# A change to a kernel

A Trainium2 kernel in raw Bass. Each change is traced through the code before it is run; then its result is given, and at the end why.

## The inputs

From the reference program:

~~~python
kernel_name = 'mk_conv_preact_d4_conv_nchw128_921e75'
~~~

The reference program's inputs, by name, type and shape:

~~~text
x: float32 [4, 128, 128, 128]
L0_conv_ln_w: float32 [128]
L0_conv_ln_b: float32 [128]
L0_conv_W_in: float32 [512, 128]
L0_conv_conv_w: float32 [256, 4]
L0_conv_conv_b: float32 [256]
L0_conv_W_xproj: float32 [40, 256]
L0_conv_W_dt: float32 [256, 8]
L0_conv_b_dt: float32 [256]
L0_conv_A_log: float32 [256, 16]
L0_conv_D: float32 [256]
L0_conv_W_out: float32 [128, 256]
L1_conv_w_kg: float32 [36, 32, 3, 3]
L1_conv_b_kg: float32 [36]
L1_conv_w_pw: float32 [128, 32, 1, 1]
L1_conv_b_pw: float32 [128]
L2_conv_weight: float32 [8, 128, 128, 3, 3]
L2_conv_bias_e: float32 [8, 128]
L2_conv_fc_w: float32 [8, 128]
L2_conv_fc_b: float32 [8]
L2_conv_se_w1: float32 [16, 128]
L2_conv_se_w2: float32 [128, 16]
L3_conv_weight: float32 [128, 128, 3, 3]
L3_conv_conv_bias: float32 [128]
L3_conv_bias: float32 [1]
~~~

## The kernel

This version passes the check below. Parts that the changes do not touch are left out, as marked.

~~~python
from contextlib import ExitStack
import numpy as np
import concourse.bass as bass
from concourse import mybir
from concourse.bass import ds
F32 = mybir.dt.float32
F32R = mybir.dt.float32r
ALU = mybir.AluOpType
ACT = mybir.ActivationFunctionType
BATCH, C, H, W = 4, 128, 128, 128
ROWS = 4
T = ROWS * W
TILES = H // ROWS
HALVES = 2
DS = 16
TAPS = 9
KERNELS = 4 * TAPS
MODES = 16
RING = 2
DEEP = 4
LEAD = 3
BC_BANKS = 3
PADW = W + 2
LN_EXP = "natural_log_exp_and_others"
EXP_TANH = "exp_and_others"
def shape_tables():
# ... lines 27 to 30 left out
    state_sel = np.zeros((C, 2 * DS))
    for n in range(2 * DS):
        state_sel[32 + n, n] = state_sel[64 + n, n] = 1.0
    tap_sel = np.zeros((C, TAPS, C))
    for k in range(TAPS):
        for m in range(C):
            tap_sel[m // 32 * TAPS + k, k, m] = tap_sel[64 + m // 32 * TAPS + k, k, m] = 1.0
    shift_sel = np.zeros((C, 3, C))
    for kx in range(3):
        for m in range(KERNELS):
# ... lines 41 to 62 left out
                tb[j, r, fy, 0, r], tb[j, r, fy, 1, r] = np.cos(ph) / (H * W), -np.sin(ph) / (H * W)
    return {
        "t_square": np.stack([eye, eye - mean, mean, group], 1).reshape(C, 4 * C),
        "t_state_sel": state_sel, "t_tap_sel": tap_sel.reshape(C, TAPS * C),
        "t_shift_sel": shift_sel.reshape(C, 3 * C),
        "t_fw": fw.reshape(W, 32), "t_fh": fh.reshape(H, 64), "t_rot": rot.reshape(1, -1),
        "t_ta": ta.reshape(C, TILES * 32), "t_tb": tb.reshape(C, T),
    }
def build(nc, io, out):
    ctx = ExitStack()
    with ctx:
        def sb(name, shape, dt=F32):
            return ctx.enter_context(nc.sbuf_tensor(name, shape, dt))
        def sem(name):
            return ctx.enter_context(nc.semaphore(name))
        xres = sb("xres", [C, (H + 2) * W])
        square = sb("square", [C, 4 * C])
        ident, center, meanmat, groupmat = (square[:, C * k:C * (k + 1)] for k in range(4))
        state_sel = sb("state_sel", [C, 2 * DS], F32R)
        tap_sel = sb("tap_sel", [C, TAPS, C], F32R)
        hl = [sb(f"hl{p}", [C, T], F32R) for p in range(2)]
        w_in = sb("w_in", [C, 4 * C])
        w_x = sb("w_x", [C, HALVES, C])
# ... lines 86 to 103 left out
        ones = sb("ones", [C, HALVES])
        ones2 = ones[:, :].unsqueeze(2)
        stats = sb("stats", [C, TILES, 6])
        ARENA = 2048 + 27660 + 1024
        arena = sb("arena", [C, ARENA])
        at = [0]
        def take(n, k=None):
            a = arena[:, at[0]:at[0] + n]
            at[0] += n
            assert at[0] <= ARENA
            return a
        def halves(n=T):
            return take(HALVES * n).rearrange("p (h t) -> p h t", h=HALVES)
        xin, tmp_z, tmp_u, du, yd = halves(T + 3), halves(), halves(), halves(), halves()
        g_tile, sq, rs = tmp_u[:, 0, :], tmp_u[:, 1, :], tmp_u[:, 0, :]
        xn, dts = take(T), take(T)
        u, zs, delta = ([halves() for _ in range(2)] for _ in range(3))
        dA, dBu, hst, prod = ([halves() for _ in range(DEEP)] for _ in range(4))
        b_sb = [take(T) for _ in range(DEEP)]
        at[0] = 0
        w2 = take(TAPS * C).rearrange("p (k o) -> p k o", k=TAPS)
        w3 = take(TAPS * C).rearrange("p (k o) -> p k o", k=TAPS)
        se_w1, se_w2 = take(C), take(C)
# ... lines 127 to 129 left out
        win = [take(6 * PADW).rearrange("p (r w) -> p r w", r=6) for _ in range(2)]
# ... lines 131 to 144 left out
        ta = [take(32) for _ in range(2)]
        low = [take(C) for _ in range(2)]
        out_buf = [sum_pool, sum_dve]
        bank = [ctx.enter_context(nc.psum_tensor(f"bank{k}", [C, T], F32)) for k in range(8)]
        work0, work1 = bank[0], bank[1]
        b_ps, c_ps, y_ps = bank[2:4], bank[4:6], bank[6:8]
        o_ps = bank[1:4] + bank[6:7]
        names = """weights_in tables_in late_in prep_pool prep_dve prep_pe prep_act
# ... lines 153 to 155 left out
            dt_ready v_done abs_done exp_done sp_ready delta_ready du_ready
            bbc_ready bs_ready dbu_ready da_ready scan_ready st_saved cbc_ready prod_ready prod_used
            y_ready yz_ready proj_ready x0_upd
            win1 bycol_ps bycol_ready kern_ready kh_ready kl_ready bc_ready prod1_ready addp_done
            sump_ready pw_ready x1_upd
            avg_ready se1_ps se1_ready se2_ps seexp_ready seadd_ready se_ready seb_ready
            win2 conv2_ready gated_ready x2_upd
            g3_ready rowt_ps rowt_ready dftw_ps dftw_ready dftt_ps dftt_ready spec_ps
            xt_ready rot1_done rot2_done o_ps o_ready ta_ready low_ps low_ready
            win3 conv3_ready out_ready pads_done""".split()
        S = {n: sem(n) for n in names}
        x_in = [sem(f"x_in{k}") for k in range(8)]
        stored = [sem(f"stored{p}") for p in range(2)]
        def px(i, rows=ROWS, up=0):
            return xres[:, ds(W * (1 - up) + T * i, rows * W)]
        def pairs(eng, tile):
            tile(0, 0, 0, 2)
            tile(1, 1, 1, 2)
            with eng.Fori(1, TILES // 2 - 1) as k:
                tile(2 * k, 0, 2, 2)
                tile(2 * k + 1, 1, 2, 2)
            tile(TILES - 2, 0, 2, 1)
            tile(TILES - 1, 1, 2, 0)
        loads = [
# ... lines 180 to 184 left out
            (conv_b, io["conv_b"]), (dt_b, io["b_dt"]), (d_skip, io["d"]),
            (b_kg[0:36, :], io["b_kg"]), (b_kg[64:100, :], io["b_kg"]), (b_pw, io["b_pw"]),
            (b_e, io["b_e"]), (b_l3, io["b_l3"]), (b_one, io["b_one"].partition_broadcast(C)),
            (arena[:, 0:TAPS * C], io["t_tap_sel"]), (arena[:, 2048:2048 + 2 * DS], io["t_state_sel"]),
        ]
        for g in range(4):
            lo = 32 * g
# ... lines 192 to 198 left out
        def _(sp):
            for name in ("bs_ready", "prod_ready", "dftw_ready",
                         "x1_upd"):
                sp.sem_inc(S[name], RING)
            for name in ("scan_ready", "prod_used", "st_saved", "dbu_ready"):
                sp.sem_inc(S[name], DEEP)
            sp.sem_inc(S["prod1_ready"], BC_BANKS)
            for p in range(2):
                sp.sem_inc(stored[p], 16)
            sp.wait_ge(S["prep_pool"], 5)
            for dst, src in loads:
                sp.dma_start(dst, src).then_inc(S["weights_in"], 16)
            with sp.Fori(0, BATCH) as b:
                for p in range(2):
                    sp.wait_ge(stored[p], 16 * (TILES // 2) * b + 16)
                for k in range(8):
                    sp.dma_start(xres[:, W + 2048 * k:W + 2048 * (k + 1)],
                                 io["x"][ds(b, 1), :, 2048 * k:2048 * (k + 1)].rearrange("b c t -> (b c) t")
                                 ).then_inc(x_in[k], 16)
                sp.wait_ge(S["x0_upd"], TILES * (b + 1))
                for dst, src in ((w2, io["w2"]), (w3, io["w3"]), (se_w1, io["se_w1"]), (se_w2, io["se_w2"]),
                                 (tab_a, io["t_ta"]), (tab_b, io["t_tb"]), (fw, io["t_fw"]), (fh, io["t_fh"]),
                                 (rot, io["t_rot"].partition_broadcast(C))):
                    sp.dma_start(dst, src).then_inc(S["late_in"], 16)
                def store(i, p, seen, left):
                    sp.wait_ge(S["out_ready"], TILES * b + i + 1)
                    sp.dma_start(out[ds(b, 1), :, ds(T * i, T)].rearrange("b c t -> (b c) t"),
                                 out_buf[p]).then_inc(stored[p], 16)
                pairs(sp, store)
            for p in range(2):
                sp.wait_ge(stored[p], 16 * (TILES // 2) * BATCH + 16)
        @block.tensor
        def _(pe):
            def mm(dst, lhs, rhs, start=True, stop=True):
                return pe.matmul(dst, lhs, rhs, start=start, stop=stop)
# ... lines 234 to 238 left out
            with pe.Fori(0, BATCH) as b:
                def group_norm(layer):
                    s = 4 * b + layer + 1
                    pe.wait_ge(S["mv_ready"], s)
                    mm(work0[:, 0:1], groupmat, mv[:, 0:1]).then_inc(S["gmean_ps"], 1)
                    pe.wait_ge(S["gvar_ready"], s)
                    mm(work1[:, 0:1], groupmat, gvar).then_inc(S["gvar_ps"], 1)
                group_norm(0)
                def front(t, step, first=False):
                    if step == 11:
                        pe.wait_ge(S["g_ready"], t + 1)
                        if not first:
                            pe.wait_ge(S["v_done"], 2 * t)
                        mm(work1[:, :], center, g_tile).then_inc(S["cen_ready"], 1)
                    if step == 13:
                        pe.wait_ge(S["sq_ready"], t + 1)
                        mm(work0[:, :], meanmat, sq).then_inc(S["var_ready"], 1)
# ... lines 256 to 279 left out
                def post(t, i, left):
                    if left:
                        pe.wait_ge(S["z_evac"], 2 * t + 6)
                    pe.wait_ge(S["yz_ready"], t + 1)
                    mm(work1[:, :], w_out[:, 0, :], yd[:, 0, :], stop=False)
                    mm(work1[:, :], w_out[:, 1, :], yd[:, 1, :], start=False, stop=False)
                    mm(work1[:, :], ident, px(i), start=False).then_inc(S["proj_ready"], 1)
                def bcast_b(t, r, n):
                    q = DS * t + n
                    if n == 0:
                        pe.wait_ge(S["l_ready"], t + 1)
                    pe.wait_ge(S["bs_ready"], q + 1)
                    mm(b_ps[n % 2][:, :], state_sel[:, n:n + 1].broadcast_to([C, C]), hl[r][:, :]).then_inc(S["bbc_ready"], 1)
                def bcast_c(t, r, n):
                    q = DS * t + n
                    pe.wait_ge(S["prod_ready"], q + 1)
                    mm(c_ps[n % 2][:, :], state_sel[:, DS + n:DS + n + 1].broadcast_to([C, C]), hl[r][:, :]).then_inc(S["cbc_ready"], 1)
                def skip_u(t, r, seen):
                    if seen:
                        pe.wait_ge(S["y_ready"], t)
                    for h in range(HALVES):
                        mm(y_ps[h][:, :], w_skip[:, h, :], u[r][:, h, :], stop=False)
                def sum_y(t, n):
                    q = DS * t + n
                    pe.wait_ge(S["prod_ready"], q + 1 + RING)
                    for h in range(HALVES):
                        m = mm(y_ps[h][:, :], ident, prod[n % DEEP][:, h, :], start=False, stop=(n == DS - 1))
                    m.then_inc(S["prod_used"], 1)
# ... lines 308 to 345 left out
                def by_columns(t, p, ky):
                    if ky == 0:
                        pe.wait_ge(S["win1"], t + 1)
                    m = mm(bank[2][:, :].rearrange("p (r w) -> p r w", r=ROWS), w_kg[:, ky, :],
                           win[p][:, ky:ky + ROWS, 1:W + 1], start=(ky == 0), stop=(ky == 2))
                    if ky == 2:
                        m.then_inc(S["bycol_ps"], 1)
                def join_columns(t, kx):
                    if kx == 0:
                        pe.wait_ge(S["bycol_ready"], t + 1)
                    m = mm(bank[3][:, :].rearrange("p (r w) -> p r w", r=ROWS), shift_sel[:, kx, :],
                           by_column[:, :, kx:kx + W], start=(kx == 0), stop=(kx == 2))
                    if kx == 2:
                        m.then_inc(S["kern_ready"], 1)
                def pointwise(t, p):
                    pe.wait_ge(S["x1_upd"], t + 1)
                    mm(bank[p][:, :], w_pw[:, :], prods[p][:, TAPS - 1, :], stop=False)
                    pe.wait_ge(S["sump_ready"], t + 1)
                    mm(bank[p][:, :], w_pw[:, :], prods[p][:, 0, :], start=False).then_inc(S["pw_ready"], 1)
                for ky in range(3):
                    by_columns(t0, 0, ky)
                for kx in range(3):
                    join_columns(t0, kx)
                def tile1(i, p, seen, left):
                    t = TILES * b + i
                    for k in range(TAPS):
                        if k == 0:
                            pe.wait_ge(S["kl_ready"], t + 1)
                        pe.wait_ge(S["prod1_ready"], TAPS * t + k + 1)
                        mm(bank[4 + k % BC_BANKS][:, :], tap_sel[:, k, :], hl[p][:, :]).then_inc(S["bc_ready"], 1)
                        if left and 2 <= k < 5:
                            by_columns(t + 1, 1 - p, k - 2)
                        if left and k >= 6:
                            join_columns(t + 1, k - 6)
                    if seen:
                        pointwise(t - 1, 1 - p)
                pairs(pe, tile1)
                pe.wait_ge(S["prod1_ready"], TAPS * (t0 + TILES) + BC_BANKS)
                pointwise(t0 + TILES - 1, 1)
                group_norm(2)
                pe.wait_ge(S["late_in"], 16 * 9 * (b + 1))
                pe.wait_ge(S["avg_ready"], b + 1)
                mm(work0[:, 0:1], se_w1, avg).then_inc(S["se1_ps"], 1)
                pe.wait_ge(S["se1_ready"], b + 1)
                mm(work1[:, 0:1], se_w2, se_mid).then_inc(S["se2_ps"], 1)
                def conv(dst, w, p, k, stop):
                    return mm(dst[:, :].rearrange("p (r w) -> p r w", r=ROWS), w[:, k, :],
                              win[p][:, k // 3:k // 3 + ROWS, k % 3:k % 3 + W], start=(k == 0), stop=stop)
                def tile2(i, p, seen, left):
                    t = TILES * b + i
                    pe.wait_ge(S["win2"], t + 1)
                    if seen == 2:
                        pe.wait_ge(S["gated_ready"], t - 1)
                    for k in range(TAPS):
                        m = conv(bank[2 + p], w2, p, k, k == TAPS - 1)
                    m.then_inc(S["conv2_ready"], 1)
                pairs(pe, tile2)
                group_norm(3)
                def spectrum(i, p, seen, left):
                    t = TILES * b + i
                    pe.wait_ge(S["g3_ready"], t + 1)
                    if seen == 2:
                        pe.wait_ge(S["rowt_ready"], t - 1)
                    for r in range(ROWS):
                        m = pe.transpose(bank[2 + p][:, W * r:W * (r + 1)], g_norm[p][:, W * r:W * (r + 1)], ident)
                    m.then_inc(S["rowt_ps"], 1)
                    if seen:
                        dft_rows(t - 1, 1 - p)
                    if not left:
                        dft_rows(t, p)
                def dft_rows(t, p):
                    pe.wait_ge(S["rowt_ready"], t + 1)
                    pe.wait_ge(S["dftw_ready"], t + 1)
                    for r in range(ROWS):
                        m = mm(bank[4 + p][:, 32 * r:32 * (r + 1)], row_t[p][:, W * r:W * (r + 1)], fw)
                    m.then_inc(S["dftw_ps"], 1)
# ... lines 422 to 432 left out
                    m = mm(work0[:, 32 * fy:32 * (fy + 1)], dft_wt[:, 2 * fy + 1, :], fh[:, 32:64], start=False)
                m.then_inc(S["spec_ps"], 1)
                def conv3(t, p):
                    pe.wait_ge(S["win3"], t + 1)
                    for k in range(TAPS):
                        conv(bank[4 + p], w3, p, k, False)
                conv3(t0, 0)
                conv3(t0 + 1, 1)
                for k in range(TAPS):
# ... lines 442 to 446 left out
                def low_rows(t, p):
                    pe.wait_ge(S["ta_ready"], t + 1)
                    for j in range(4):
                        m = mm(bank[6 + p][32 * j:32 * (j + 1), 0:C], ta[p], o_t[:, j, :])
                    m.then_inc(S["low_ps"], 1)
                pe.wait_ge(S["o_ready"], b + 1)
                low_rows(t0, 0)
                def tile3(i, p, seen, left):
                    t = TILES * b + i
                    if seen == 2:
                        pe.wait_ge(S["out_ready"], t - 1)
                        conv3(t, p)
                    if left:
                        low_rows(t + 1, 1 - p)
                    pe.wait_ge(S["low_ready"], t + 1)
                    mm(bank[4 + p][:, :], low[p], tab_b, start=False).then_inc(S["conv3_ready"], 1)
                pairs(pe, tile3)
        @block.scalar
        def _(act):
# ... lines 466 to 468 left out
            with act.Fori(0, BATCH) as b:
                def group_norm(layer):
                    s = 4 * b + layer + 1
                    act.wait_ge(S["gvar_ps"], s)
                    act.activation(glog, work1[:, 0:1], ACT.Ln, bias=eps_gn).then_inc(S["glog_ready"], 1)
                    act.wait_ge(S["glog_ready"], s)
                    act.activation(grstd, glog, ACT.Exp, scale=-0.5).then_inc(S["grstd_ready"], 1)
                act.preload_act_table_set(LN_EXP)
                group_norm(0)
                def front(t, step):
                    if step == 12:
                        act.wait_ge(S["cen_ready"], t + 1)
                        act.activation(sq, work1[:, :], ACT.Square).then_inc(S["sq_ready"], 1)
                    if step == 14:
                        act.wait_ge(S["var_ready"], t + 1)
                        act.activation(rs, work0[:, :], ACT.Ln, bias=eps_gn).then_inc(S["lnv_ready"], 1)
                        act.wait_ge(S["lnv_ready"], t + 1)
                        act.activation(rs, rs, ACT.Exp, scale=-0.5).then_inc(S["rs_ready"], 1)
# ... lines 487 to 533 left out
                def copy_y(t, seen):
                    act.wait_ge(S["prod_used"], DS * (t + 1) + DEEP)
                    if seen:
                        act.wait_ge(S["proj_ready"], t)
                    for h in range(HALVES):
                        a = act.activation(yd[:, h, :], y_ps[h][:, :], ACT.Copy)
                    a.then_inc(S["y_ready"], 1)
                def update(t, i):
                    act.wait_ge(S["proj_ready"], t + 1)
                    act.activation(px(i), work1[:, :], ACT.Copy).then_inc(S["x0_upd"], 1)
                def copy_b(t, n):
                    q = DS * t + n
                    act.wait_ge(S["bbc_ready"], q + 1)
                    act.wait_ge(S["dbu_ready"], q + 1)
                    act.activation(b_sb[n % DEEP], b_ps[n % 2][:, :], ACT.Copy).then_inc(S["bs_ready"], 1)
                def decay(t, r, n):
                    q = DS * t + n
                    if n == 0:
                        act.wait_ge(S["delta_ready"], t + 1)
                    act.wait_ge(S["scan_ready"], q + 1)
                    for h in range(HALVES):
                        a = act.activation(dA[n % DEEP][:, h, :], delta[r][:, h, :], ACT.Exp,
                                           scale=a_neg[:, h, n:n + 1])
                    a.then_inc(S["da_ready"], 1)
# ... lines 558 to 592 left out
                def head(t, p):
                    act.wait_ge(S["bycol_ps"], t + 1)
                    act.activation(by_column[:, :, 1:W + 1], bank[2][:, :].rearrange("p (r w) -> p r w", r=ROWS),
                                   ACT.Copy).then_inc(S["bycol_ready"], 1)
                    act.wait_ge(S["kern_ready"], t + 1)
                    act.activation(hl[p][:, :], bank[3][:, :], ACT.Identity, bias=b_kg).then_inc(S["kh_ready"], 1)
                head(t0, 0)
                def tile1(i, p, seen, left):
                    if left:
                        head(TILES * b + i + 1, 1 - p)
                pairs(act, tile1)
                group_norm(2)
                act.wait_ge(S["se1_ps"], b + 1)
                act.activation(se_mid, work0[:, 0:1], ACT.Relu).then_inc(S["se1_ready"], 1)
                act.wait_ge(S["se2_ps"], b + 1)
                act.activation(se_exp, work1[:, 0:1], ACT.Exp, scale=-1.0).then_inc(S["seexp_ready"], 1)
                act.wait_ge(S["seb_ready"], b + 1)
                def tile2(i, p, seen, left):
                    t = TILES * b + i
                    act.wait_ge(S["conv2_ready"], t + 1)
                    if seen == 2:
                        act.wait_ge(S["x2_upd"], t - 1)
                    act.activation(gated[p], bank[2 + p][:, :], ACT.Identity, scale=se,
                                   bias=se_b).then_inc(S["gated_ready"], 1)
                pairs(act, tile2)
                group_norm(3)
                def spectrum(i, p, seen, left):
                    t = TILES * b + i
                    act.wait_ge(S["rowt_ps"], t + 1)
                    if seen == 2:
                        act.wait_ge(S["dftw_ps"], t - 1)
                    act.activation(row_t[p], bank[2 + p][:, :], ACT.Copy).then_inc(S["rowt_ready"], 1)
                pairs(act, spectrum)
                for j in range(8):
                    act.wait_ge(S["dftt_ps"], 8 * b + j + 1)
                    act.activation(dft_wt[:, 4 * j:4 * (j + 1), :],
                                   bank[2 + j % 2][:, :].rearrange("p (f c) -> p f c", f=4),
                                   ACT.Copy).then_inc(S["dftt_ready"], 1)
                act.wait_ge(S["o_ps"], b + 1)
                for j in range(4):
                    a = act.activation(o_t[:, j, :], o_ps[j][:, 0:C], ACT.Copy)
                a.then_inc(S["o_ready"], 1)
                def tile3(i, p, seen, left):
                    t = TILES * b + i
                    act.wait_ge(S["low_ps"], t + 1)
                    if seen == 2:
                        act.wait_ge(S["conv3_ready"], t - 1)
                    act.activation(low[p], bank[6 + p][:, 0:C], ACT.Copy).then_inc(S["low_ready"], 1)
                pairs(act, tile3)
        @block.gpsimd
        def _(pool):
            for m in (w_x[:, :, :], w_dt[:, :, :], w_kg[:, :, :], w_pw[:, :]):
# ... lines 645 to 647 left out
            with pool.Fori(0, BATCH) as b:
                def step_size(t, r):
                    pool.wait_ge(S["sp_ready"], t + 1)
                    pool.tensor_tensor(delta[r], delta[r], tmp_z, ALU.add).then_inc(S["delta_ready"], 1)
                def input_gain(t, r, start=False):
                    pool.wait_ge(S["delta_ready"], t + 1)
                    if not start:
                        pool.wait_ge(S["dbu_ready"], DS * t + DEEP)
                    pool.tensor_tensor(du, delta[r], u[r], ALU.mult).then_inc(S["du_ready"], 1)
                def drive(t, n):
                    q = DS * t + n
                    if n == 0:
                        pool.wait_ge(S["du_ready"], t + 1)
                    pool.wait_ge(S["bs_ready"], q + 1 + RING)
                    pool.wait_ge(S["scan_ready"], q + 1)
                    pool.tensor_tensor(dBu[n % DEEP], du, b_sb[n % DEEP].unsqueeze(1).broadcast_to([C, HALVES, T]),
                                       ALU.mult).then_inc(S["dbu_ready"], 1)
                def save(t, n):
                    pool.wait_ge(S["scan_ready"], DS * t + n + 1 + DEEP)
                    pool.tensor_tensor(state[:, :, n:n + 1], hst[n % DEEP][:, :, T - 1:T], ones2,
                                       ALU.mult).then_inc(S["st_saved"], 1)
                def gate(t, r):
                    pool.wait_ge(S["y_ready"], t + 1)
                    pool.wait_ge(S["zs_ready"], t + 1)
                    pool.tensor_tensor(yd, yd, zs[r], ALU.mult).then_inc(S["yz_ready"], 1)
# ... lines 673 to 694 left out
                def tile1(i, p, seen, left):
                    t = TILES * b + i
                    pr = prods[p]
                    for half in range(2):
                        pool.wait_ge(S["prod1_ready"], TAPS * t + 4 * (half + 1) + BC_BANKS)
                        lo = 4 * half
                        pool.tensor_tensor(pr[:, lo:lo + 2, :], pr[:, lo:lo + 2, :], pr[:, lo + 2:lo + 4, :],
                                           ALU.add).then_inc(S["addp_done"], 1)
                    pool.wait_ge(S["addp_done"], 3 * t + 2)
                    pool.tensor_tensor(pr[:, 0:2, :], pr[:, 0:2, :], pr[:, 4:6, :],
                                       ALU.add).then_inc(S["addp_done"], 1)
                    pool.wait_ge(S["addp_done"], 3 * t + 3)
                    pool.tensor_tensor(pr[:, 0, :], pr[:, 0, :], pr[:, 1, :], ALU.add).then_inc(S["sump_ready"], 1)
                pairs(pool, tile1)
                pool.wait_ge(S["late_in"], 16 * 9 * (b + 1))
                pool.wait_ge(S["o_ready"], b + 1)
                def tile3(i, p, seen, left):
                    t = TILES * b + i
                    if seen == 2:
                        pool.wait_ge(S["low_ps"], t - 1)
                    pool.tensor_tensor(ta[p], tab_a[:, ds(32 * i, 32)], ones[:, 0:1].broadcast_to([C, 32]),
                                       ALU.mult).then_inc(S["ta_ready"], 1)
                pairs(pool, tile3)
        @block.vector
        def _(dve):
            done = S["prep_dve"]
            dve.wait_ge(S["weights_in"], loaded)
            dve.wait_ge(S["prep_pe"], 1)
            dve.tensor_copy(tap_sel[:, :, :], arena[:, 0:TAPS * C].rearrange("p (k m) -> p k m", k=TAPS))
            dve.tensor_copy(state_sel[:, :], arena[:, 2048:2048 + 2 * DS])
            dve.memset(eps_gn, 1e-5)
            for h in range(HALVES):
                dve.tensor_scalar(w_skip[:, h, :], ident, d_skip[:, h:h + 1], None, ALU.mult)
# ... lines 728 to 732 left out
            dve.tensor_scalar(conv_b, conv_b, 0.5, None, ALU.mult)
            dve.tensor_scalar(conv_w[:, :, :], conv_w[:, :, :], 0.5, None, ALU.mult).then_inc(done, 1)
            dve.wait_ge(done, 1)
            dve.tensor_tensor(conv_b3, conv_w[:, :, 3:4].squeeze(2), bias_in[:, 0:2], ALU.mult).then_inc(done, 1)
            dve.wait_ge(done, 2)
            dve.tensor_tensor(conv_b3, conv_b3, conv_b, ALU.add).then_inc(done, 1)
            dve.wait_ge(S["prep_act"], 1)
            dve.tensor_scalar(a_neg[:, :, :], a_neg[:, :, :], -1.0, None, ALU.mult).then_inc(done, 1)
            dve.wait_ge(done, 4)
            with dve.Fori(0, BATCH) as b:
                def tile_stats(i):
                    dve.bn_stats(stats[:, ds(i, 1), :].rearrange("p a s -> p (a s)"), px(i)).then_inc(S["stats_done"], 1)
                def group_norm(layer):
                    s = 4 * b + layer + 1
                    dve.wait_ge(S["stats_done"], TILES * s)
                    dve.memset(spare, 0.0)
                    dve.bn_aggr(mv, stats[:, :, :].rearrange("p t s -> p (t s)")).then_inc(S["mv_ready"], 1)
                    dve.wait_ge(S["mv_ready"], s)
                    dve.wait_ge(S["gmean_ps"], s)
                    dve.tensor_copy(gmean, work0[:, 0:1]).then_inc(S["gmean_ready"], 1)
                    dve.wait_ge(S["gmean_ready"], 2 * s - 1)
                    dve.tensor_tensor(dmean, mv[:, 0:1], gmean, ALU.subtract).then_inc(S["gmean_ready"], 1)
                    dve.wait_ge(S["gmean_ready"], 2 * s)
                    dve.scalar_tensor_tensor(out=gvar, in0=dmean, scalar=dmean, in1=mv[:, 1:2], op0=ALU.mult,
                                             op1=ALU.add).then_inc(S["gvar_ready"], 1)
                    dve.wait_ge(S["grstd_ready"], s)
                def normalise(dst, src):
                    return dve.tensor_scalar(dst, src, gmean, grstd, ALU.subtract, ALU.mult)
                def window(i, p, counter):
                    normalise(win[p][:, :, 1:W + 1],
                              px(i, 6, 1).rearrange("p (r w) -> p r w", r=6)).then_inc(S[counter], 1)
                def pad_rows(layer):
                    for r in (0, H + 1):
                        dve.tensor_scalar(xres[:, W * r:W * (r + 1)], ident, 0.0, gmean, ALU.mult,
                                          ALU.add).then_inc(S["pads_done"], 1)
                    dve.wait_ge(S["pads_done"], 6 * b + 2 * layer)
# ... lines 769 to 773 left out
                def taps(t, r, k):
                    for h in range(HALVES):
                        if k < 2:
                            dve.wait_ge(S["tap_done"], 6 * t + 2 * (2 - k) - 1 + h)
                        dve.scalar_tensor_tensor(out=u[r][:, h, :], in0=xin[:, h, k:k + T],
                                                 scalar=conv_w[:, h, k:k + 1], in1=u[r][:, h, :],
                                                 op0=ALU.mult, op1=ALU.add).then_inc(S["tap_done"], 1)
                def front(t, i, step, first=False):
                    if step == 10:
                        if not first:
                            dve.wait_ge(S["u_ready"], t)
                        normalise(g_tile, px(i)).then_inc(S["g_ready"], 1)
                    if step == 15:
                        dve.wait_ge(S["rs_ready"], t + 1)
                        dve.tensor_tensor(xn, work1[:, :], rs, ALU.mult).then_inc(S["xn_ready"], 1)
# ... lines 789 to 807 left out
                def post(t, i, r, step):
                    if step == 8:
                        dve.wait_ge(S["x0_upd"], t + 1)
                        tile_stats(i)
                def scan(t, n, start):
                    q = DS * t + n
                    dve.wait_ge(S["da_ready"], q + 1)
                    dve.wait_ge(S["dbu_ready"], q + 1 + DEEP)
                    dve.wait_ge(S["st_saved"], q + 1)
                    if not start:
                        dve.wait_ge(S["prod_ready"], q - 1)
                    for h in range(HALVES):
                        a = dve.tensor_tensor_scan(hst[n % DEEP][:, h, :], dA[n % DEEP][:, h, :], dBu[n % DEEP][:, h, :],
                                                   0.0 if start else state[:, h, n:n + 1], ALU.mult, ALU.add)
                    a.then_inc(S["scan_ready"], 1)
                def read_out(t, n):
                    q = DS * t + n
                    dve.wait_ge(S["scan_ready"], q + 1 + DEEP)
                    dve.wait_ge(S["cbc_ready"], q + 1)
                    dve.wait_ge(S["prod_used"], q + 1)
                    dve.tensor_tensor(prod[n % DEEP], hst[n % DEEP], c_ps[n % 2][:, :].unsqueeze(1).broadcast_to(
                        [C, HALVES, T]), ALU.mult).then_inc(S["prod_ready"], 1)
# ... lines 830 to 860 left out
                def rest(t, p):
                    dve.wait_ge(S["kh_ready"], t + 1)
                    dve.scalar_tensor_tensor(out=hl[p][64:128, :], in0=bank[3][64:128, :],
                                             scalar=b_kg[64:128, :], in1=hl[p][64:128, :].bitcast(F32),
                                             op0=ALU.add, op1=ALU.subtract).then_inc(S["kl_ready"], 1)
                def update1(t, i, p):
                    dve.wait_ge(S["pw_ready"], t + 1)
                    dve.scalar_tensor_tensor(out=px(i), in0=bank[p][:, :], scalar=b_pw, in1=px(i),
                                             op0=ALU.add, op1=ALU.add).then_inc(S["x1_upd"], 1)
                def stats1(t, i):
                    dve.wait_ge(S["x1_upd"], t + 1 + RING)
                    tile_stats(i)
                window(0, 0, "win1")
                rest(t0, 0)
                def tile1(i, p, seen, left):
                    t = TILES * b + i
                    if left:
                        dve.wait_ge(S["prod1_ready"], TAPS * t + BC_BANKS)
                        window(i + 1, 1 - p, "win1")
                    if seen == 2:
                        dve.wait_ge(S["pw_ready"], t - 1)
                    for k in range(TAPS):
                        dve.wait_ge(S["bc_ready"], TAPS * t + k + 1)
                        dve.tensor_tensor(prods[p][:, k, :].rearrange("p (r w) -> p r w", r=ROWS),
                                          bank[4 + k % BC_BANKS][:, :].rearrange("p (r w) -> p r w", r=ROWS),
                                          win[p][:, k // 3:k // 3 + ROWS, k % 3:k % 3 + W],
                                          ALU.mult).then_inc(S["prod1_ready"], 1)
                        if k == 2 and seen == 2:
                            update1(t - 2, i - 2, p)
                        if k == 5 and seen == 2:
                            stats1(t - 2, i - 2)
                    if left:
                        rest(t + 1, 1 - p)
                pairs(dve, tile1)
                for back_to in (2, 1):
                    i = TILES - back_to
                    update1(t0 + i, i, i % 2)
                    stats1(t0 + i, i)
# ... lines 899 to 901 left out
                dve.wait_ge(S["seexp_ready"], b + 1)
                dve.tensor_scalar(se, se_exp, 1.0, None, ALU.add).then_inc(S["seadd_ready"], 1)
                dve.wait_ge(S["seadd_ready"], b + 1)
                dve.reciprocal(se, se).then_inc(S["se_ready"], 1)
                dve.wait_ge(S["se_ready"], b + 1)
                dve.tensor_tensor(se_b, b_e, se, ALU.mult).then_inc(S["seb_ready"], 1)
                def update2(t, i, p):
                    dve.wait_ge(S["gated_ready"], t + 1)
                    dve.tensor_tensor(px(i), gated[p], px(i), ALU.add).then_inc(S["x2_upd"], 1)
                    dve.wait_ge(S["x2_upd"], t + 1)
                    tile_stats(i)
                window(0, 0, "win2")
                def tile2(i, p, seen, left):
                    t = TILES * b + i
                    if left:
                        if seen:
                            dve.wait_ge(S["conv2_ready"], t)
                        window(i + 1, 1 - p, "win2")
                    if seen:
                        dve.wait_ge(S["win2"], t + (2 if left else 1))
                        update2(t - 1, i - 1, 1 - p)
                pairs(dve, tile2)
                update2(t0 + TILES - 1, TILES - 1, 1)
                group_norm(3)
                pad_rows(3)
                def spectrum(i, p, seen, left):
                    t = TILES * b + i
                    if left:
                        if seen:
                            dve.wait_ge(S["rowt_ps"], t)
                        normalise(g_norm[1 - p], px(i + 1)).then_inc(S["g3_ready"], 1)
                    if seen:
                        keep_rows(t - 1, i - 1, 1 - p)
                    if not left:
                        keep_rows(t, i, p)
                def keep_rows(t, i, p):
                    dve.wait_ge(S["dftw_ps"], t + 1)
                    dve.tensor_copy(dft_w[:, ds(ROWS * i, ROWS), :],
                                    bank[4 + p][:, 0:32 * ROWS].rearrange("p (h f) -> p h f", h=ROWS)
                                    ).then_inc(S["dftw_ready"], 1)
                normalise(g_norm[0], px(0)).then_inc(S["g3_ready"], 1)
                pairs(dve, spectrum)
                window(0, 0, "win3")
                window(1, 1, "win3")
                def rotate(dst, src, axis, k):
                    cos, sin = (rot[:, T * (2 * axis + a):T * (2 * axis + a + 1)] for a in range(2))
                    x4, s4, r4 = (v.rearrange("p (y r x) -> p y r x", y=MODES, r=2) for v in (src, sin, rot_tmp))
                    q = (TAPS - 1) * b + k
                    for r in range(2):
                        a = dve.tensor_tensor(r4[:, :, r, :], x4[:, :, 1 - r, :], s4[:, :, r, :], ALU.mult)
                    dve.tensor_tensor(dst, src, cos, ALU.mult).then_inc(S["rot1_done"], 1)
                    dve.wait_ge(S["rot1_done"], q)
                    dve.tensor_tensor(dst, dst, rot_tmp, ALU.add).then_inc(S["xt_ready"], 1)
                dve.wait_ge(S["spec_ps"], b + 1)
                dve.tensor_copy(x_tap[:, 0, :], work0[:, :]).then_inc(S["xt_ready"], 1)
# ... lines 957 to 960 left out
                def store_tile(t, i, p):
                    dve.wait_ge(S["conv3_ready"], t + 1)
                    dve.wait_ge(stored[p], 8 * (t - p) + 16)
                    dve.scalar_tensor_tensor(out=out_buf[p], in0=bank[4 + p][:, :], scalar=b_l3, in1=px(i),
                                             op0=ALU.add, op1=ALU.add).then_inc(S["out_ready"], 1)
                def tile3(i, p, seen, left):
                    t = TILES * b + i
                    if left and seen:
                        dve.wait_ge(S["conv3_ready"], t)
                        window(i + 1, 1 - p, "win3")
                    if seen:
                        store_tile(t - 1, i - 1, 1 - p)
                pairs(dve, tile3)
                store_tile(t0 + TILES - 1, TILES - 1, 1)
_SHAPE = (BATCH, C, H, W)
def kernel(**inputs):
# ... lines 977 to 979 left out
    def halves(a):
        return a.reshape(HALVES, C, -1).transpose(1, 0, 2)
    def column(a):
        return a.reshape(-1, 1)
    def taps(a):
        return a.reshape(a.shape[0], a.shape[1], TAPS).transpose(1, 2, 0)
# ... lines 986 to 996 left out
        "w2": taps(x["L2_conv_weight"][0]), "b_e": column(x["L2_conv_bias_e"][0]),
        "se_w1": np.pad(x["L2_conv_se_w1"].T, ((0, 0), (0, C - 16))),
        "se_w2": np.pad(x["L2_conv_se_w2"].T, ((0, C - 16), (0, 0))),
        "w3": taps(x["L3_conv_weight"]), "b_l3": column(x["L3_conv_conv_bias"]),
# ... lines 1001 to 1005 left out
    io = {k[3:]: nc.dram_tensor(k, v.shape, F32, kind="ExternalInput").ap() for k, v in arrays.items()}
    out = nc.dram_tensor("out", (BATCH, C, H * W), F32, kind="ExternalOutput").ap()
# ... lines 1008 to 1011 left out
~~~

## The check

Each version is built for the chip and then run in the instruction-level simulator with its race detector on. The run must end, and the outputs must be finite and agree with the reference within bounds. A version can fail by a data race, a semaphore race, a deadlock, NaN or inf, wrong values, a read of memory that it has not written, or a refusal by the build. The simulator fills memory that was never written with NaN and refuses most reads of bytes that still belong to an earlier tile. The race detector takes semaphore waits and drains, with what follows from them, as order. Queue order serves between TensorE's matmuls and transposes, except in the row-tile case below; on another engine it does not order a compute instruction's write after an earlier compute instruction's read, whatever the distance. It also counts as data races, when nothing orders them, two engines on one PSUM bank and 32-partition quadrant, reads included; two matmuls from different row tiles of one tiling mode into one bank and quadrant; and two Pool instructions in which different Q7 cores both read or both write the same 16 partitions, the cores being counted from each operand's start partition. A wait on an engine's compute instruction covers its earlier compute instructions. Most reads of SBUF or PSUM bytes last written under another tensor's name are refused, padding included.

## Change 1, to the kernel above

~~~diff
--- before.py
+++ after.py
@@ -31,10 +31,9 @@
     state_sel = np.zeros((C, 2 * DS))
     for n in range(2 * DS):
         state_sel[32 + n, n] = state_sel[64 + n, n] = 1.0
-    tap_sel = np.zeros((C, TAPS, C))
-    for k in range(TAPS):
-        for m in range(C):
-            tap_sel[m // 32 * TAPS + k, k, m] = tap_sel[64 + m // 32 * TAPS + k, k, m] = 1.0
+    kernel_sel = np.zeros((C, KERNELS))
+    for m in range(KERNELS):
+        kernel_sel[m, m] = kernel_sel[64 + m, m] = 1.0
     shift_sel = np.zeros((C, 3, C))
     for kx in range(3):
         for m in range(KERNELS):
@@ -63,7 +62,7 @@
                 tb[j, r, fy, 0, r], tb[j, r, fy, 1, r] = np.cos(ph) / (H * W), -np.sin(ph) / (H * W)
     return {
         "t_square": np.stack([eye, eye - mean, mean, group], 1).reshape(C, 4 * C),
-        "t_state_sel": state_sel, "t_tap_sel": tap_sel.reshape(C, TAPS * C),
+        "t_state_sel": state_sel, "t_kernel_sel": kernel_sel,
         "t_shift_sel": shift_sel.reshape(C, 3 * C),
         "t_fw": fw.reshape(W, 32), "t_fh": fh.reshape(H, 64), "t_rot": rot.reshape(1, -1),
         "t_ta": ta.reshape(C, TILES * 32), "t_tb": tb.reshape(C, T),
@@ -79,7 +78,7 @@
         square = sb("square", [C, 4 * C])
         ident, center, meanmat, groupmat = (square[:, C * k:C * (k + 1)] for k in range(4))
         state_sel = sb("state_sel", [C, 2 * DS], F32R)
-        tap_sel = sb("tap_sel", [C, TAPS, C], F32R)
+        kernel_sel = sb("kernel_sel", [C, KERNELS], F32R)
         hl = [sb(f"hl{p}", [C, T], F32R) for p in range(2)]
         w_in = sb("w_in", [C, 4 * C])
         w_x = sb("w_x", [C, HALVES, C])
@@ -104,14 +103,15 @@
         ones = sb("ones", [C, HALVES])
         ones2 = ones[:, :].unsqueeze(2)
         stats = sb("stats", [C, TILES, 6])
-        ARENA = 2048 + 27660 + 1024
-        arena = sb("arena", [C, ARENA])
-        at = [0]
-        def take(n, k=None):
-            a = arena[:, at[0]:at[0] + n]
-            at[0] += n
-            assert at[0] <= ARENA
-            return a
+        def carve(tensor):
+            at = [0]
+            def take(n):
+                at[0] += n
+                assert at[0] <= tensor.shape[1]
+                return tensor[:, at[0] - n:at[0]]
+            return take
+        with nc.sbuf_tensor("arena0", [C, 30732], F32) as arena0:
+            take = carve(arena0)
         def halves(n=T):
             return take(HALVES * n).rearrange("p (h t) -> p h t", h=HALVES)
         xin, tmp_z, tmp_u, du, yd = halves(T + 3), halves(), halves(), halves(), halves()
@@ -120,7 +120,8 @@
         u, zs, delta = ([halves() for _ in range(2)] for _ in range(3))
         dA, dBu, hst, prod = ([halves() for _ in range(DEEP)] for _ in range(4))
         b_sb = [take(T) for _ in range(DEEP)]
-        at[0] = 0
+        arena = sb("arena", [C, 24760])
+        take = carve(arena)
         w2 = take(TAPS * C).rearrange("p (k o) -> p k o", k=TAPS)
         w3 = take(TAPS * C).rearrange("p (k o) -> p k o", k=TAPS)
         se_w1, se_w2 = take(C), take(C)
@@ -145,6 +146,8 @@
         ta = [take(32) for _ in range(2)]
         low = [take(C) for _ in range(2)]
         out_buf = [sum_pool, sum_dve]
+        w_hl = [sb(f"w_hl{k}", [C, TAPS, C], F32R) for k in range(2)]
+        win_hl = [[sb(f"win_hl{p}{k}", [C, 6, PADW], F32R) for k in range(2)] for p in range(2)]
         bank = [ctx.enter_context(nc.psum_tensor(f"bank{k}", [C, T], F32)) for k in range(8)]
         work0, work1 = bank[0], bank[1]
         b_ps, c_ps, y_ps = bank[2:4], bank[4:6], bank[6:8]
@@ -159,10 +162,10 @@
             win1 bycol_ps bycol_ready kern_ready kh_ready kl_ready bc_ready prod1_ready addp_done
             sump_ready pw_ready x1_upd
             avg_ready se1_ps se1_ready se2_ps seexp_ready seadd_ready se_ready seb_ready
-            win2 conv2_ready gated_ready x2_upd
+            w_rounded w_split win2 rounded2 split2 conv2_ready gated_ready x2_upd
             g3_ready rowt_ps rowt_ready dftw_ps dftw_ready dftt_ps dftt_ready spec_ps
             xt_ready rot1_done rot2_done o_ps o_ready ta_ready low_ps low_ready
-            win3 conv3_ready out_ready pads_done""".split()
+            win3 rounded3 split3 conv3_ready out_ready pads_done""".split()
         S = {n: sem(n) for n in names}
         x_in = [sem(f"x_in{k}") for k in range(8)]
         stored = [sem(f"stored{p}") for p in range(2)]
@@ -185,7 +188,7 @@
             (conv_b, io["conv_b"]), (dt_b, io["b_dt"]), (d_skip, io["d"]),
             (b_kg[0:36, :], io["b_kg"]), (b_kg[64:100, :], io["b_kg"]), (b_pw, io["b_pw"]),
             (b_e, io["b_e"]), (b_l3, io["b_l3"]), (b_one, io["b_one"].partition_broadcast(C)),
-            (arena[:, 0:TAPS * C], io["t_tap_sel"]), (arena[:, 2048:2048 + 2 * DS], io["t_state_sel"]),
+            (arena[:, 0:KERNELS], io["t_kernel_sel"]), (arena[:, C:C + 2 * DS], io["t_state_sel"]),
         ]
         for g in range(4):
             lo = 32 * g
@@ -372,7 +375,8 @@
                         if k == 0:
                             pe.wait_ge(S["kl_ready"], t + 1)
                         pe.wait_ge(S["prod1_ready"], TAPS * t + k + 1)
-                        mm(bank[4 + k % BC_BANKS][:, :], tap_sel[:, k, :], hl[p][:, :]).then_inc(S["bc_ready"], 1)
+                        sel = kernel_sel[:, :].rearrange("p (g k) -> p g k", g=4)[:, :, k:k + 1]
+                        mm(bank[4 + k % BC_BANKS][:, :], sel.broadcast_to([C, 4, 32]), hl[p][:, :]).then_inc(S["bc_ready"], 1)
                         if left and 2 <= k < 5:
                             by_columns(t + 1, 1 - p, k - 2)
                         if left and k >= 6:
@@ -388,17 +392,20 @@
                 mm(work0[:, 0:1], se_w1, avg).then_inc(S["se1_ps"], 1)
                 pe.wait_ge(S["se1_ready"], b + 1)
                 mm(work1[:, 0:1], se_w2, se_mid).then_inc(S["se2_ps"], 1)
-                def conv(dst, w, p, k, stop):
-                    return mm(dst[:, :].rearrange("p (r w) -> p r w", r=ROWS), w[:, k, :],
-                              win[p][:, k // 3:k // 3 + ROWS, k % 3:k % 3 + W], start=(k == 0), stop=stop)
+                def conv(dst, p, stop):
+                    for k in range(TAPS):
+                        for w_part, x_part in ((0, 0), (0, 1), (1, 0)):
+                            m = mm(dst[:, :].rearrange("p (r w) -> p r w", r=ROWS), w_hl[w_part][:, k, :],
+                                   win_hl[p][x_part][:, k // 3:k // 3 + ROWS, k % 3:k % 3 + W],
+                                   start=(k == 0 and w_part == x_part), stop=(stop and k == TAPS - 1 and w_part == 1))
+                    return m
+                pe.wait_ge(S["w_split"], 2 * b + 1)
                 def tile2(i, p, seen, left):
                     t = TILES * b + i
-                    pe.wait_ge(S["win2"], t + 1)
+                    pe.wait_ge(S["split2"], t + 1)
                     if seen == 2:
                         pe.wait_ge(S["gated_ready"], t - 1)
-                    for k in range(TAPS):
-                        m = conv(bank[2 + p], w2, p, k, k == TAPS - 1)
-                    m.then_inc(S["conv2_ready"], 1)
+                    conv(bank[2 + p], p, True).then_inc(S["conv2_ready"], 1)
                 pairs(pe, tile2)
                 group_norm(3)
                 def spectrum(i, p, seen, left):
@@ -433,9 +440,9 @@
                     m = mm(work0[:, 32 * fy:32 * (fy + 1)], dft_wt[:, 2 * fy + 1, :], fh[:, 32:64], start=False)
                 m.then_inc(S["spec_ps"], 1)
                 def conv3(t, p):
-                    pe.wait_ge(S["win3"], t + 1)
-                    for k in range(TAPS):
-                        conv(bank[4 + p], w3, p, k, False)
+                    pe.wait_ge(S["split3"], t + 1)
+                    conv(bank[4 + p], p, False)
+                pe.wait_ge(S["w_split"], 2 * b + 2)
                 conv3(t0, 0)
                 conv3(t0 + 1, 1)
                 for k in range(TAPS):
@@ -601,14 +608,26 @@
                     if left:
                         head(TILES * b + i + 1, 1 - p)
                 pairs(act, tile1)
+                def round_weights(w):
+                    act.activation(w_hl[0][:, :, :], w, ACT.Copy).then_inc(S["w_rounded"], 1)
+                def round_window(t, p, layer):
+                    act.wait_ge(S[f"win{layer}"], t + 1)
+                    act.activation(win_hl[p][0][:, :, :], win[p], ACT.Copy).then_inc(S[f"rounded{layer}"], 1)
+                act.wait_ge(S["late_in"], 16 * 9 * (b + 1))
+                round_weights(w2)
                 group_norm(2)
                 act.wait_ge(S["se1_ps"], b + 1)
                 act.activation(se_mid, work0[:, 0:1], ACT.Relu).then_inc(S["se1_ready"], 1)
                 act.wait_ge(S["se2_ps"], b + 1)
                 act.activation(se_exp, work1[:, 0:1], ACT.Exp, scale=-1.0).then_inc(S["seexp_ready"], 1)
                 act.wait_ge(S["seb_ready"], b + 1)
+                round_window(t0, 0, 2)
                 def tile2(i, p, seen, left):
                     t = TILES * b + i
+                    if left:
+                        if seen:
+                            act.wait_ge(S["conv2_ready"], t)
+                        round_window(t + 1, 1 - p, 2)
                     act.wait_ge(S["conv2_ready"], t + 1)
                     if seen == 2:
                         act.wait_ge(S["x2_upd"], t - 1)
@@ -623,11 +642,14 @@
                         act.wait_ge(S["dftw_ps"], t - 1)
                     act.activation(row_t[p], bank[2 + p][:, :], ACT.Copy).then_inc(S["rowt_ready"], 1)
                 pairs(act, spectrum)
+                round_weights(w3)
                 for j in range(8):
                     act.wait_ge(S["dftt_ps"], 8 * b + j + 1)
                     act.activation(dft_wt[:, 4 * j:4 * (j + 1), :],
                                    bank[2 + j % 2][:, :].rearrange("p (f c) -> p f c", f=4),
                                    ACT.Copy).then_inc(S["dftt_ready"], 1)
+                for p in range(2):
+                    round_window(t0 + p, p, 3)
                 act.wait_ge(S["o_ps"], b + 1)
                 for j in range(4):
                     a = act.activation(o_t[:, j, :], o_ps[j][:, 0:C], ACT.Copy)
@@ -638,6 +660,9 @@
                     if seen == 2:
                         act.wait_ge(S["conv3_ready"], t - 1)
                     act.activation(low[p], bank[6 + p][:, 0:C], ACT.Copy).then_inc(S["low_ready"], 1)
+                    if left and seen:
+                        act.wait_ge(S["conv3_ready"], t)
+                        round_window(t + 1, 1 - p, 3)
                 pairs(act, tile3)
         @block.gpsimd
         def _(pool):
@@ -720,8 +745,8 @@
             done = S["prep_dve"]
             dve.wait_ge(S["weights_in"], loaded)
             dve.wait_ge(S["prep_pe"], 1)
-            dve.tensor_copy(tap_sel[:, :, :], arena[:, 0:TAPS * C].rearrange("p (k m) -> p k m", k=TAPS))
-            dve.tensor_copy(state_sel[:, :], arena[:, 2048:2048 + 2 * DS])
+            dve.tensor_copy(kernel_sel[:, :], arena[:, 0:KERNELS])
+            dve.tensor_copy(state_sel[:, :], arena[:, C:C + 2 * DS])
             dve.memset(eps_gn, 1e-5)
             for h in range(HALVES):
                 dve.tensor_scalar(w_skip[:, h, :], ident, d_skip[:, h:h + 1], None, ALU.mult)
@@ -892,6 +917,15 @@
                     if left:
                         rest(t + 1, 1 - p)
                 pairs(dve, tile1)
+                def split_weights(w, k):
+                    dve.wait_ge(S["w_rounded"], 2 * b + k)
+                    dve.tensor_tensor(w_hl[1][:, :, :], w, w_hl[0][:, :, :].bitcast(F32),
+                                      ALU.subtract).then_inc(S["w_split"], 1)
+                def split_window(t, p, layer):
+                    dve.wait_ge(S[f"rounded{layer}"], t + 1)
+                    dve.tensor_tensor(win_hl[p][1][:, :, :], win[p], win_hl[p][0][:, :, :].bitcast(F32),
+                                      ALU.subtract).then_inc(S[f"split{layer}"], 1)
+                split_weights(w2, 1)
                 for back_to in (2, 1):
                     i = TILES - back_to
                     update1(t0 + i, i, i % 2)
@@ -911,15 +945,18 @@
                     dve.wait_ge(S["x2_upd"], t + 1)
                     tile_stats(i)
                 window(0, 0, "win2")
+                window(1, 1, "win2")
+                split_window(t0, 0, 2)
                 def tile2(i, p, seen, left):
                     t = TILES * b + i
                     if left:
-                        if seen:
-                            dve.wait_ge(S["conv2_ready"], t)
-                        window(i + 1, 1 - p, "win2")
+                        split_window(t + 1, 1 - p, 2)
                     if seen:
                         dve.wait_ge(S["win2"], t + (2 if left else 1))
                         update2(t - 1, i - 1, 1 - p)
+                    if left == 2:
+                        dve.wait_ge(S["split2"], t + 1)
+                        window(i + 2, p, "win2")
                 pairs(dve, tile2)
                 update2(t0 + TILES - 1, TILES - 1, 1)
                 group_norm(3)
@@ -941,8 +978,12 @@
                                     ).then_inc(S["dftw_ready"], 1)
                 normalise(g_norm[0], px(0)).then_inc(S["g3_ready"], 1)
                 pairs(dve, spectrum)
+                split_weights(w3, 2)
                 window(0, 0, "win3")
                 window(1, 1, "win3")
+                split_window(t0, 0, 3)
+                split_window(t0 + 1, 1, 3)
+                window(2, 0, "win3")
                 def rotate(dst, src, axis, k):
                     cos, sin = (rot[:, T * (2 * axis + a):T * (2 * axis + a + 1)] for a in range(2))
                     x4, s4, r4 = (v.rearrange("p (y r x) -> p y r x", y=MODES, r=2) for v in (src, sin, rot_tmp))
@@ -966,10 +1007,12 @@
                 def tile3(i, p, seen, left):
                     t = TILES * b + i
                     if left and seen:
-                        dve.wait_ge(S["conv3_ready"], t)
-                        window(i + 1, 1 - p, "win3")
+                        split_window(t + 1, 1 - p, 3)
                     if seen:
                         store_tile(t - 1, i - 1, 1 - p)
+                    if left == 2 and seen:
+                        dve.wait_ge(S["split3"], t + 1)
+                        window(i + 2, p, "win3")
                 pairs(dve, tile3)
                 store_tile(t0 + TILES - 1, TILES - 1, 1)
 _SHAPE = (BATCH, C, H, W)
~~~

### Trace

1. The diff in order.
 - Tables: `tap_sel` [C, 9, C] becomes `kernel_sel` [C, 36], as table, SBUF tensor and load.
 - Arena: layer 0 tiles come from `arena0` [C, 30732], whose `with` closes at once; later layers use `arena` [C, 24760], allocated afterwards.
 - New SBUF: `w_hl` (2 × [C, 9, 128]) and `win_hl` (4 × [C, 6, 130]), all F32R.
 - New semaphores: `w_rounded`, `w_split`, `rounded2`, `split2`, `rounded3`, `split3`.
 - Tensor engine: `tile1` broadcasts `kernel_sel`; `conv` makes 27 matmuls from hi/lo parts; waits on `win2`/`win3` become `split2`/`split3`, plus `w_split`.
 - Scalar engine: `round_weights`, `round_window`.
 - Vector engine: prep copies, `split_weights`, `split_window`, and windows issued one tile earlier in layers 2 and 3.

2. Selector. The old `tap_sel[:, k, m]` had ones at rows `m // 32 * 9 + k` and 64 more. The new column g*9+k has ones at rows g*9+k and 64+g*9+k, and `sel.broadcast_to([C, 4, 32])` repeats it for output columns 32g..32g+31. For k=8, m=100: old row 3*9+8=35; new g=3, row 35. Equal. The partition comes from dim 0, and later dims step 9 and 0 inside a 36-element row, which is the form the Trainium skill's SBUF page allows. The F32R tensor is written by `dve.tensor_copy(kernel_sel...)` from `arena[:, 0:KERNELS]`, loaded under the same name.

3. Space and aliasing, in floats. `arena0`: 1030 + 4*1024 = 5126; `xn`, `dts` 6150; `u, zs, delta` 12294; 16 halves 28678; `b_sb` 30726, within 30732. After it closes, `arena` ends at 24760, `w_hl` at 27064, `win_hl` at about 27064 + 4*780 = 30184. With stack allocation the peak stays 30732, as before, and `tap_sel` has shrunk. So `w_hl` and `win_hl` lie over `prod` and `b_sb`.

4. Is the aliasing ordered? The first write to `w_hl` follows `act.wait_ge(S["late_in"], 16 * 9 * (b + 1))`. Those DMAs follow `sp.wait_ge(S["x0_upd"], TILES * (b + 1))`, hence all projections and all `sum_y` matmuls reading `prod`; `b_sb` was consumed by `drive` before the scans that feed them. In the other direction, next batch's x loads wait for `stored`, hence all `out_ready`, hence all conv matmuls. Both directions are ordered. Pad columns of `win` are written in left-out lines; the older code overwrote them each batch in layer 0 too, so they are not decided by this change as printed.

5. Weights. `round_weights(w2)` → `w_rounded` 2b+1 → `split_weights(w2, 1)` waits 2b+1 → `w_split` 2b+1, which the tensor engine awaits. `round_weights(w3)` rewrites `w_hl[0]` after the scalar engine awaited every `conv2_ready` in `tile2`; those convs had awaited `w_split`, so the vector read is finished as well. `split_weights(w3, 2)` waits `w_rounded` 2b+2, after those convs. Ordered.

6. Layer 2, b=0.
 - Prologue: `window(0,0)`, `window(1,1)` make win2=2; `split_window(t0,0,2)` waits rounded2≥1, given by the scalar prologue.
 - Trip i=0: the scalar engine rounds tile 1 before waiting for conv2, so split(1) proceeds; then `dve.wait_ge(S["split2"], t + 1)` is ≥1 before `window(2, 0)` rewrites `win[0]`.
 - Trip i=10: round(11) into `win_hl[1][0]` waits conv2_ready≥10, so conv of tile 9 is over; split(11) waits rounded2≥12; `update2` of tile 9 waits win2≥12; then split2≥11 and `window(12, 0)`.
 - Trip 30: split(31), no window. Trip 31: neither. Counts: 2+30=32 windows, 1+31 splits, 1+31 rounds.
 The window overwrites `win[p]` only after an explicit wait on the split that read it, and that split waited for the scalar read. `window(i+2)` reads rows of tiles i+1..i+3, none of them updated yet.

7. Does layer 3 stall? The scalar engine does `round_weights(w3)`, eight `dftt` copies, then rounds of tiles 0 and 1, all before `o_ps`. The vector engine splits 0 and 1 before waiting for `spec_ps`. `conv3(t0, 0)` and `conv3(t0 + 1, 1)` then pass. At i=1: split(2) needs rounded3≥3, issued after conv3_ready≥1, which `tile3(0)` on the tensor engine gives. At i=2: split(3) needs round(3), after conv3_ready≥2, given by `tile3(1)`; `conv3(2)` needs out_ready≥1, given by `store_tile(0)`. At i=30 round and split 31 complete the counts. No cycle appears.

8. Layer 3 steady state: `if left == 2 and seen:` gives windows 3..31 for i=1..29, each behind `dve.wait_ge(S["split3"], t + 1)`. With the prologue's three windows that is 32.

9. Layer 3 prologue. The lines are
 `window(0, 0, "win3")`
 `window(1, 1, "win3")`
 `split_window(t0, 0, 3)`
 `split_window(t0 + 1, 1, 3)`
 `window(2, 0, "win3")`
 Question: what orders the last, which writes `win[0][:, :, 1:W + 1]`, after split(0), which reads `win[0]` as in0?
 - `window` is `normalise(...).then_inc(...)` with no wait inside; `normalise` is one `tensor_scalar`.
 - The only wait between split(0) and `window(2, 0)` is the one inside split(1): rounded3≥t0+2.
 - That value comes from the scalar engine's round(1), which waits only `S["win3"], t + 1`, i.e. window(1). Round(1) never waits on `split3`, so nothing from split(0) flows back. Its wait on win3 covers windows 0 and 1, both issued before split(0).
 - The scalar read of `win[0]` in round(0) is covered, since split(0) awaited rounded3≥t0+1. Only the vector engine's own read is uncovered.
 The check states that on an engine other than TensorE queue order does not order a write after an earlier read, whatever the distance. The Trainium skill's vector engine page calls the DRAIN a start-to-start gap and not a visibility fence, so it supplies no wait. Both `tile2` and `tile3` carry the `split` wait for exactly this reuse; this prologue has none. The read of `win[0]` by split(0) and the write by window(2) are therefore unordered on every schedule, in batch 0 already.

10. Values, for completeness. hi*hi + hi*lo + lo*hi leaves only the lo*lo term out. `start` is true only for k=0 with parts (0,0), and `stop` only on the last of 27 in layer 2; in layer 3 the `low`/`tab_b` matmul with `start=False` closes the group in the same bank. In F32 the subtraction reads the rounded bits through `.bitcast(F32)`, the pattern `rest` uses. No value fault emerges.

11. Weighing. Build legality is the smaller doubt (the three-dimensional broadcast weight operand). No deadlock or foreign-name read was found. The certain fault is step 9: in the layer 3 prologue `window(2, 0, "win3")` overwrites `win[0]` while nothing orders it after `split_window(t0, 0, 3)`. The forecast is a data race report on that pair.

Verdict before the run: it fails with a data race (chance of passing: 6 in 100).

### Result

The version was refused by the build.

~~~text
AssertionError: matmul: the stationary operand (lhsT) lowers to [[36, 128], [9, 4], [0, 32]], which must be a [K, M] pattern with exactly one free dimension (got 3 dims including the partition dim); slice or rearrange lhsT so its free dims merge (the compiler back end: "RHS AP can only have one free dimension")
  line 386, in _: pairs(pe, tile1)
  line 175, in pairs: tile(0, 0, 0, 2)
  line 379, in tile1: mm(bank[4 + k % BC_BANKS][:, :], sel.broadcast_to([C, 4, 32]), hl[p][:, :]).then_inc(S["bc_ready"], 1)
  line 236, in mm: return pe.matmul(dst, lhs, rhs, start=start, stop=stop)
~~~

## Trying a fix

The build names the weights of `tile1`'s `mm`. `kernel_sel` has rows of 36; `rearrange` with `g=4` steps 9 over 4 groups, and `broadcast_to([C, 4, 32])` adds step 0 over 32. Steps 9 and 0 cannot merge into one free dimension of 128, so `[[36, 128], [9, 4], [0, 32]]` is refused. Change 1's `sel` line set this off. Step 2 checked only values and partitions. The weights must be 128 columns at one step: the vector engine can expand the small table once, keeping its shorter load, the single matmul per tap and the hi/lo convolutions. `state_sel`'s broadcasts and `w_hl[w_part][:, k, :]` have one free dimension. The race of step 9, which the refusal hid, is mended too: `window(2, 0, "win3")` needs a wait on `split3`.

~~~diff
--- before.py
+++ after.py
@@ -79,5 +79,5 @@
         ident, center, meanmat, groupmat = (square[:, C * k:C * (k + 1)] for k in range(4))
         state_sel = sb("state_sel", [C, 2 * DS], F32R)
-        kernel_sel = sb("kernel_sel", [C, KERNELS], F32R)
+        kernel_sel = sb("kernel_sel", [C, TAPS, C], F32R)
         hl = [sb(f"hl{p}", [C, T], F32R) for p in range(2)]
         w_in = sb("w_in", [C, 4 * C])
@@ -376,6 +376,5 @@
                             pe.wait_ge(S["kl_ready"], t + 1)
                         pe.wait_ge(S["prod1_ready"], TAPS * t + k + 1)
-                        sel = kernel_sel[:, :].rearrange("p (g k) -> p g k", g=4)[:, :, k:k + 1]
-                        mm(bank[4 + k % BC_BANKS][:, :], sel.broadcast_to([C, 4, 32]), hl[p][:, :]).then_inc(S["bc_ready"], 1)
+                        mm(bank[4 + k % BC_BANKS][:, :], kernel_sel[:, k, :], hl[p][:, :]).then_inc(S["bc_ready"], 1)
                         if left and 2 <= k < 5:
                             by_columns(t + 1, 1 - p, k - 2)
@@ -746,5 +745,7 @@
             dve.wait_ge(S["weights_in"], loaded)
             dve.wait_ge(S["prep_pe"], 1)
-            dve.tensor_copy(kernel_sel[:, :], arena[:, 0:KERNELS])
+            for k in range(TAPS):
+                sel = arena[:, 0:KERNELS].rearrange("p (g k) -> p g k", g=4)[:, :, k:k + 1]
+                dve.tensor_copy(kernel_sel[:, k, :].rearrange("p (g m) -> p g m", g=4), sel.broadcast_to([C, 4, 32]))
             dve.tensor_copy(state_sel[:, :], arena[:, C:C + 2 * DS])
             dve.memset(eps_gn, 1e-5)
@@ -984,4 +985,5 @@
                 split_window(t0, 0, 3)
                 split_window(t0 + 1, 1, 3)
+                dve.wait_ge(S["split3"], t0 + 1)
                 window(2, 0, "win3")
                 def rotate(dst, src, axis, k):
~~~

Each stationary operand is now 128 adjacent elements. The nine copies write disjoint slices before the same `prep_dve` increments as before. `kernel_sel` grows by 1116 floats to the 1152 that `tap_sel` held, with the arena peak still 30732, so space should return to the original total. The added wait asks for `t0 + 1`, which the earlier `split_window(t0, 0, 3)` supplies, so it cannot deadlock. The remaining risk is a race or a stale tensor name in code left out. Chance of passing: 77 in 100.

The patched version passed the check.

The run confirms that the build accepts 128 adjacent weight columns and that no race is reported; the patched version was not run on a chip. The patch cures the refusal but gives up the small resident selector: `kernel_sel` is 1152 floats again, while table and load stay small. The `split3` wait was not tested alone. "Step 2 checked only values and partitions" is too narrow: that step also checked that `arena[:, 0:KERNELS]` was "loaded under the same name".

## Why change 1 failed

The deciding rule comes from the build's message: a matmul's stationary operand is a [K, M] pattern "with exactly one free dimension". Two free dimensions like these, of 4 and 32 elements, merge only where the outer step equals the inner count times the inner step. Before the change `tap_sel[:, k, :]` met this, since the expanded table lay in SBUF with adjacent columns.

On a chip. The build refuses this version, so no program exists and nothing reaches a chip.

The trace in hindsight. Step 2 rightly showed that the new operand selects the same rows, then took its form as legal because of where an operand's partitions come from. That does not settle how many free dimensions a stationary operand may have. Writing the new pattern beside `state_sel[:, n:n + 1].broadcast_to([C, C])`, whose free part is one dimension, would have shown the difference. Step 11 named the "three-dimensional broadcast weight operand" and ranked it "the smaller doubt", although a build refusal comes before any race, so its forecast of a data race report was wrong.

The race of step 9 was never run: the failing version stopped at the build, and the patched version carries the wait on `split3`. The reasoning of step 9 agrees with the printed lines and with the check's rule for a write after an earlier read, so it is likely a second fault. The space sums of step 3 recount correctly.

To carry over. When a change gives a matmul a new view as its stationary operand, broadcast or not, write out the operand's [step, count] pairs and check that its free dimensions merge into one; a grouped broadcast with steps 9 and 0 does not.
